# A change to a kernel

A Trainium2 kernel in raw Bass. Each change is traced through the code before it is run; then its result is given, and at the end why.

## The kernel

This version passes the check below. Parts that the changes do not touch are left out, as marked.

~~~python
from contextlib import ExitStack
import numpy as np
import concourse.bass as bass
from concourse import mybir
F32 = mybir.dt.float32
F16 = mybir.dt.float16
BF16 = mybir.dt.bfloat16
I32 = mybir.dt.int32
U32 = mybir.dt.uint32
ALU = mybir.AluOpType
ACT = mybir.ActivationFunctionType
AX = mybir.AxisListType
RMAX = bass.bass_isa.ReduceOp.max
P = 128
EPS = 1e-5
PASSES = ((0, 0), (0, 1), (1, 0))
def decoder_layer(nc, t_in, out):
    x_d, ctx_d = t_in["x"], t_in["ctx_4096"]
    NB, S, D = x_d.shape
# ... lines 20 to 24 left out
    KC = D // P
    HC = HD // P
    GB = 4
    NG = NB // GB
    TG = GB * S
    NT = NB * S
# ... lines 31 to 33 left out
    TT = NT // P
    HALF = 512
    CP = [min(P, CTX - c * P) for c in range(-(-CTX // P))]
    CC = len(CP)
    XS = 1024.0
    QZ = GU * FF // 8 // 64
    assert NG == 4 and NB % GB == 0 and TG <= 512 and D == 2 * HALF and NI % 2 == 0 and TT % 2 == 0 and KC == 8 and LASTC == P // 2
# ... lines 41 to 46 stand in the diff
    idx_d = nc.dram_tensor("index_scratch", (2 * D + FF,), BF16).ap()
    seld_d = nc.dram_tensor("down_selection_scratch", (NI, P, P), BF16).ap()
    with ExitStack() as ctx:
        def sem(name):
            return ctx.enter_context(nc.semaphore(name))
# ... lines 52 to 54 left out
        arena = sb("arena", [P, ARENA // 4], F32)
        def carve(byte, shape, dt):
            size = {F32: 4, I32: 4, U32: 4, F16: 2, BF16: 2}[dt]
            n = int(np.prod(shape)) * size
            assert byte % 4 == 0 and n % 4 == 0 and byte + n <= ARENA, (byte, n)
            v = arena[:, byte // 4:(byte + n) // 4]
            if dt is not F32:
                v = v.bitcast(dt)
            if len(shape) == 2:
                v = v.rearrange("p (a b) -> p a b", b=shape[1])
            elif len(shape) == 3:
                v = v.rearrange("p (a b c) -> p a b c", b=shape[1], c=shape[2])
            elif len(shape) == 4:
                v = v.rearrange("p (a b c d) -> p a b c d", b=shape[1], c=shape[2], d=shape[3])
            return v
        at_x2t = 0
        at_tab = at_x2t + KC * NT * 4
        at_rest = at_tab + 4 * 2 * D + 2 * FP + 2 * 2 * D
        at_xs = at_rest
        at_xt = at_xs + 2 * D * 4
        at_yo = at_xt + KC * TG * 4
        at_gt = at_yo + 2 * D * 4
        at_m = at_gt + KC * TG * 4
# ... lines 78 to 81 left out
        x2t = carve(at_x2t, [2, KC, NT], F16)
        wk = carve(at_x2t, [KC, D], F32)
        wq = [carve(at_x2t + KC * D * 4 + i * KC * P * 4, [KC, P], F32) for i in range(2)]
        sel = [carve(at_tab + m * 4 * P, [2, P], BF16) for m in range(2)]
        tabc = [carve(at_tab + 8 * P + s * 8 * P, [2, 2 * P], BF16) for s in range(2)]
        selc = carve(at_tab + 24 * P, [P], BF16)
# ... lines 88 to 93 stand in the diff
        gtp = carve(at_gt, [2, KC, TG], F16)
        acc_u = carve(at_ctxt, [D], F32)
        part = carve(at_ctxt + 4 * D, [D], F32)
        acc_v = carve(at_ub, [D], F32)
        qkt = carve(at_gt, [2 * HC, TG], F32)
        pr = carve(at_gt + 2 * HC * TG * 4, [GB, S], F32)
        pt = carve(at_gt + (2 * HC + 1) * TG * 4, [GB, S], F32)
        otp = carve(at_gt + (2 * HC + 2) * TG * 4, [2, HC, TG], F16)
        m32 = carve(at_m - 8 * D, [KC, D], F32)
        mp = carve(at_m, [KC, 2, D], F16)
        wqkv = carve(at_m - 2 * 3 * HD * 4, [KC, 3 * HD], F32)
        wqp = carve(at_m, [KC, 2, 3 * HD], F16)
        wo = carve(at_xs, [HC, D], F32)
        wop = carve(at_m + KC * 3 * HD * 4, [HC, 2, D], F16)
        xs = carve(at_ctx, [GB, D], F32)
        v_sb = carve(at_ctx + GB * D * 4, [GB, HD], F32)
# ... lines 110 to 116 stand in the diff
        pt3 = carve(at_pt3, [2, CC, S], F16)
        u_b = carve(at_ub, [D], F32)
# ... lines 119 to 162 left out
        ident = sb("ident", [P, P], F32)
# ... lines 164 to 191 left out
        psum = ctx.enter_context(nc.psum_tensor("psum", [P, 8 * 512], F32))
        bk = [psum[:, i * 512:(i + 1) * 512] for i in range(8)]
# ... lines 194 to 206 left out
        s_yout = [sem(f"rows_out{i}") for i in range(2)]
        s_xt = sem("xT_in_psum"); s_xh = sem("xT_hi_ready"); s_xl = sem("xT_lo_ready")
        s_wm = sem("weight_max_step"); s_wr = sem("weight_max_all"); s_wf1 = sem("weight_factor_step")
        s_wph = sem("wqkv_hi_ready"); s_wpl = sem("wqkv_lo_ready"); s_woh = sem("wo_hi_ready")
# ... lines 211 to 218 stand in the diff
        s_ub = sem("u_rows_in_psum"); s_pv = sem("bqbk_parts"); s_pu = sem("bqWk_parts"); s_uc = sem("Wqbk_parts")
        s_mm = sem("m_max_step"); s_mf = sem("m_max_all"); s_fs = sem("m_factor_step"); s_mh = sem("m_hi_ready")
# ... lines 221 to 223 left out
        s_s = sem("scores_in_psum"); s_v = sem("v_in_psum"); s_ve = sem("v_copied")
# ... lines 225 to 227 left out
        s_w = sem("attn_in_psum"); s_xb = sem("residual_plus_bo"); s_y = sem("sum_ready")
        s_st = sem("stats_ready"); s_seen = sem("stats_seen"); s_ag = sem("mean_var_ready")
        s_eps = sem("var_eps_ready")
        s_rstd = sem("rstd_ready"); s_n = sem("rows_normalised")
        s_wk = sem("wk_in"); s_wq = [sem(f"wq_in{i}") for i in range(2)]
        s_m = sem("m_in_psum"); s_me = sem("m_copied"); s_v2 = sem("v2_in_psum"); s_v2e = sem("v2_copied")
        s_tin = [sem(f"table_input{i}_in") for i in range(3)]; s_t = sem("table_step"); s_amx = sem("scale_max_all")
        s_tabo = sem("tables_out")
        s_cx = [sem(f"ctx_chunk{c}_in") for c in range(CC)]
        s_ct = sem("ctxT_in_psum"); s_cta = sem("ctxT_even_copied"); s_ctd = sem("ctxT_odd_copied")
        s_g = sem("g_in_psum"); s_ge = sem("g_copied"); s_re = sem("row_term_ready")
# ... lines 239 to 243 left out
        s_y3 = sem("sum3_ready"); s_x2t = sem("x2T_in_psum"); s_hi = sem("x2T_hi_ready"); s_lo = sem("x2T_lo_ready")
# ... lines 245 to 256 left out
        def rows(ap, n):
            return ap[bass.ds(n * S, S), :]
# ... lines 259 to 269 left out
        def known(n, limit):
            return isinstance(n, int) and n < limit
        def batches(g, has):
            for b in range(GB):
                n = g * GB + b
                yield b, n, (lambda k, b=b: has or b + k < GB)
# ... lines 276 to 279 left out
        T = {}
        @block.vector
# ... lines 282 to 287 stand in the diff
            dve.sem_inc(s_hl, 1)
            dve.sem_inc(s_hh, 1)
            dve.sem_inc(s_lo, 1)
            def norm_stats(y, k, summed, first):
# ... lines 292 to 295 left out
                dve.wait_ge(s_st, 2 * k + 2)
                dve.sem_inc(s_seen, 1)
# ... lines 298 to 303 stand in the diff
                dve.tensor_scalar(y, y, mv[0:n, 0:1], rstd[0:n, :], ALU.subtract, ALU.mult).then_inc(done, 1)
            def x_lo(g, places):
                for k in places:
                    c = KC - 1 - k
                    dve.wait_ge(s_xh, KC * g + k + 1)
                    dve.scalar_tensor_tensor(xtp[:, 1, c, :], bk[xt_bank[k % 4]][:, 0:TG], fx, xtp[:, 0, c, :],
                                             ALU.mult, ALU.subtract).then_inc(s_xl, 1)
# ... lines 311 to 337 left out
            def self_attention(g, more, beside=()):
                if more:
# ... lines 340 to 345 stand in the diff
                dve.tensor_reduce(mx1[0:S, :], bk[2][0:S, 0:TG].rearrange("p (b k) -> p b k", b=GB), AX.X,
                                  ALU.max, negate=True).then_inc(s_mx, 1)
# ... lines 348 to 356 left out
                for p in range(2):
                    dve.wait_ge(s_v, 2 * g + p + 1)
# ... lines 359 to 363 left out
                dve.tensor_copy(pt[0:S, :, :], bk[4][0:S, 0:TG].rearrange("p (b k) -> p b k", b=GB)).then_inc(s_pte, 1)
                if more:
                    x_lo(g + 1, range(KC // 2))
                for c in range(HC):
                    dve.wait_ge(s_oh, HC * g + c + 1)
                    dve.scalar_tensor_tensor(otp[:, 1, c, :], bk[3 - c][:, 0:TG], fo, otp[:, 0, c, :], ALU.mult,
                                             ALU.subtract).then_inc(s_ol, 1)
# ... lines 371 to 376 left out
                for b in range(GB):
# ... lines 378 to 389 stand in the diff
                ins.then_inc(s_t, 1)
# ... lines 391 to 477 left out
            def wo_split():
# ... lines 479 to 485 left out
                for c in range(HC):
                    dve.wait_ge(s_woh, c + 1)
                    dve.scalar_tensor_tensor(wop[:, c, 1, :], wo[:, c, :], fww[:, 1:2], wop[:, c, 0, :], ALU.mult,
                                             ALU.subtract).then_inc(s_wol, 1)
# ... lines 490 to 502 left out
            for k in range(KC):
                c = KC - 1 - k
                dve.wait_ge(s_wph, k + 1)
                dve.scalar_tensor_tensor(wqp[:, c, 1, :], wqkv[:, c, :], fww[:, 0:1], wqp[:, c, 0, :], ALU.mult,
                                         ALU.subtract).then_inc(s_wpl, 1)
# ... lines 508 to 512 left out
            group_factors(0)
            self_attention(0, True)
# ... lines 515 to 527 stand in the diff
                dve.wait_ge(s_xr3[b % 2], slot_fills(n, b))
                dve.wait_ge(s_yout[b % 2], 16 * NB // 2 + slot_fills(n, b))
                if not known(n, 2):
                    dve.wait_ge(s_x2t, 2 * (n - 1))
                dve.tensor_tensor_reduce(yo[0:S, b % 2, :], xr3[0:S, b % 2, :], u_b[0:S, :], 1.0, 0.0,
# ... lines 533 to 555 left out
            def context_largest(n):
                dve.wait_ge(s_cr, n + 1)
                dve.tensor_reduce(pwc, rows_of_max[0 if known(n, 2) else 1], AX.X, ALU.max).then_inc(s_cf, 1)
            def context_factor(n, b, undo=True):
                k = [1]
                def step(ins):
                    ins.then_inc(s_cf, 1)
                    k[0] += 1
                    dve.wait_ge(s_cf, 4 * n + k[0])
                dve.wait_ge(s_cf, 4 * n + 1)
# ... lines 566 to 581 left out
            def x2t_lo(n):
                for j in range(2):
                    dve.wait_ge(s_hi, 2 * n + j + 1)
                    dve.scalar_tensor_tensor(x2t[:, 1, 4 * j:4 * j + 4, bass.ds(n * S, S)],
                                             bk[j][:, 0:TG].rearrange("p (a t) -> p a t", a=4), XS,
                                             x2t[:, 0, 4 * j:4 * j + 4, bass.ds(n * S, S)],
                                             ALU.mult, ALU.subtract).then_inc(s_lo, 1)
            def add_attended(n, b):
# ... lines 590 to 596 left out
                for h in range(2):
                    cols = slice(h * HALF, (h + 1) * HALF)
                    dve.wait_ge(s_at, 2 * n + h + 1)
                    dve.scalar_tensor_tensor(y[:, cols], bk[6 + h][0:S, :], rc3[0:S, b:b + 1],
                                             xr3[0:S, b % 2, cols], ALU.mult, ALU.add).then_inc(s_y3, 1)
# ... lines 602 to 607 left out
            def cross_attention(g, more):
                for b, n, has in batches(g, more):
                    softmax_in(n, b)
                    if not known(n, 1):
                        normalise(n - 1, (b + 1) % 2, n + 2 if has(2) else None)
                    else:
                        context_max(n + 2, 0)
                    if has(1):
                        context_t(n + 1)
                    if has(2):
                        context_max(n + 2, 1)
                    probs_lo(n)
                    if has(2):
                        context_max(n + 2, 2)
                    add_attended(n, b)
                    if has(2):
                        context_largest(n + 2)
                        context_factor(n + 2, (b + 2) % GB)
                    if has(2):
                        context_lo(n + 2, (b + 2) % GB, 0)
                    if has(1):
# ... lines 629 to 636 stand in the diff
                        context_lo(n + 2, (b + 2) % GB, 2)
            k = [0]
# ... lines 639 to 641 left out
                dve.wait_ge(s_fs, k[0])
            def largest_of_m(lo, hi, to):
# ... lines 644 to 660 stand in the diff
                context_max(1, c)
            largest_of_m(5, 7, 1)
# ... lines 663 to 679 left out
            for c in reversed(range(KC)):
                dve.wait_ge(s_mh, KC - c)
                dve.scalar_tensor_tensor(mp[:, c, 1, :], m32[:, c, :], fm, mp[:, c, 0, :], ALU.mult,
                                         ALU.subtract).then_inc(s_ml, 1)
# ... lines 684 to 721 left out
            def hidden(i, t):
# ... lines 723 to 737 left out
                cols = slice(t * TG, (t + 1) * TG)
# ... lines 739 to 760 left out
            with dve.Fori(0, TT // 2) as e:
                for s in range(2):
# ... lines 763 to 765 left out
                    for c in range(2):
                        cols = slice(c * HALF, (c + 1) * HALF)
# ... lines 768 to 773 left out
        def _(pool):
# ... lines 775 to 793 left out
            def self_attention(g, more, largest=True):
                if more and largest:
                    x_largest(g + 1)
                for b in range(GB):
                    if b + 1 < GB:
                        add_bo(g, b + 1)
                    elif more:
                        add_bo(g + 1, 0)
                    inverse_std(g * GB + b, S)
# ... lines 803 to 843 left out
            def g_lo(k, y, q):
                t = slice(q * 2 * S, (q + 1) * 2 * S)
                pool.wait_ge(s_ge, k + 1)
                pool.tensor_tensor(gtp[:, 1, y, t], g_f, gtp[:, 0, y, t], ALU.subtract).then_inc(s_gl, 1)
            def cross_attention(g, more):
                for b, n, has in batches(g, more):
                    if not known(n, 1):
                        inverse_std(NB + n - 1, S)
                    if has(2):
                        for k in range(4):
                            g_lo(KC + 4 * n + k, 4 * (b % 2) + k, 1 - b // 2)
# ... lines 855 to 863 left out
            def low_part(q, dst, kind):
# ... lines 865 to 868 left out
                pool.tensor_tensor(dst[1], src, dst[0], ALU.subtract).then_inc(s_wl, 1)
# ... lines 870 to 876 left out
            with pool.Fori(0, NI // 2 - 1) as e:
# ... lines 878 to 881 left out
            with pool.Fori(NLN, NLN + TT) as k:
                inverse_std(k, P)
        @block.scalar
        def _(act):
            act.sem_inc(s_me, 2)
            def x_hi(g, places):
# ... lines 888 to 899 stand in the diff
                        act.activation(wop[:, c, 0, :], wo[:, c, :], ACT.Identity, scale=fww[:, 1:2]).then_inc(s_woh, 1)
                act.wait_ge(s_nm, g + 1)
                for b in range(GB):
                    act.activation(pr[0:S, b, :], bk[2][0:S, b * S:(b + 1) * S], ACT.Exp, scale=HD ** -0.5,
                                   bias=nm1[0:S, b:b + 1], accum_out=rs1[0:S, b:b + 1]).then_inc(s_exp, 1)
                if more:
                    act.wait_ge(s_xf1, 4 * g + 8)
                    x_hi(g + 1, range(KC // 2))
                for c in range(HC):
                    act.wait_ge(s_o, HC * g + c + 1)
# ... lines 910 to 915 stand in the diff
            for k in range(KC):
# ... lines 917 to 919 left out
                act.activation(wqp[:, c, 0, :], wqkv[:, c, :], ACT.Identity, scale=fww[:, 0:1]).then_inc(s_wph, 1)
            act.wait_ge(s_bias, 32)
            self_attention(0, True)
            with act.Fori(1, NG - 1) as g:
                self_attention(g, True)
            self_attention(NG - 1, False)
            wq_v = t_in["L0_xattn_Wq"].rearrange("(p c) x -> p c x", c=KC)
            def m_chunk(e, i, more):
                act.wait_ge(s_m, 2 * e + i + 1)
                if more:
                    act.wait_ge(s_uc, 4 * (2 * e + i) + 1)
# ... lines 931 to 942 stand in the diff
                               scale=kg, bias=v2s[:, y:y + 1])
                if not known(k, 1):
                    act.wait_ge(s_gl, k)
                act.activation(g_f, bk[2 + y % 2][:, 0:2 * S], ACT.Identity, scale=kg,
                               bias=v2s[:, y:y + 1]).then_inc(s_ge, 1)
            def context_t(n, chunks):
                for c in chunks:
                    act.wait_ge(s_ct, KC * n + c + 1)
                    act.activation(cxt[:, :, c, :], bkh[ct_bank[c % 4]][:, :, 0:CTX], ACT.Identity).then_inc(s_cta, 1)
            def context_hi(n, b, c):
                if c == 0:
                    act.wait_ge(s_cf, 4 * n + 4)
                act.activation(cxp[b % 2][0:CP[c], 0, c, :], cx[0:CP[c], c, :], ACT.Identity,
                               scale=fc[0:CP[c], b:b + 1]).then_inc(s_ch, 1)
            def x2t_hi(n):
                for j in range(2):
                    act.wait_ge(s_x2t, 2 * n + j + 1)
                    act.activation(x2t[:, 0, 4 * j:4 * j + 4, bass.ds(n * S, S)],
                                   bk[j][:, 0:TG].rearrange("p (a t) -> p a t", a=4),
                                   ACT.Identity, scale=XS).then_inc(s_hi, 1)
# ... lines 963 to 967 left out
            def cross_attention(g, more):
                for b, n, has in batches(g, more):
                    if has(1):
                        context_t(n + 1, CT_ACT[:4])
                    act.wait_ge(s_lm, n + 1)
                    act.activation(sp_[0:S, 0:CTX], sp_[0:S, 0:CTX], ACT.Exp, bias=nm3[0:S, :],
                                   accum_out=rs3[0:S, b:b + 1]).then_inc(s_ex3, 1)
                    if has(2):
                        g_out(KC + 4 * n, 4 * (b % 2), 1 - b // 2)
                    if has(1):
                        context_t(n + 1, CT_ACT[4:5])
                    probs_hi(n)
                    if has(1):
                        context_t(n + 1, CT_ACT[5:])
                    if has(2):
                        g_out(KC + 4 * n + 1, 4 * (b % 2) + 1, 1 - b // 2)
                        g_out(KC + 4 * n + 2, 4 * (b % 2) + 2, 1 - b // 2)
                        act.wait_ge(s_at, 2 * n + 2)
# ... lines 986 to 1009 stand in the diff
            act.wait_ge(s_v2, 1)
            act.activation(v2, bk[6][:, 0:KC], ACT.Identity)
            act.activation(c0[0:S, :], bk[6][0:S, KC:KC + 1], ACT.Identity).then_inc(s_v2e, 1)
# ... lines 1013 to 1015 left out
            for c in reversed(range(KC)):
                if c < KC - 2:
                    act.wait_ge(s_ml, KC - 2 - c)
                act.activation(mp[:, c, 0, :], m32[:, c, :], ACT.Identity, scale=fm).then_inc(s_mh, 1)
# ... lines 1020 to 1034 left out
            def high_part(q, dst, kind):
# ... lines 1036 to 1039 left out
                act.activation(dst, src, ACT.Identity).then_inc(s_wh, 1)
            def hidden(i, t):
# ... lines 1042 to 1045 left out
                act.activation(g_act[0:n, :], bk[t % 2][0:n, 0:TG], ACT.Silu, scale=inv_g[0:n, :]).then_inc(s_si, 1)
                if joint:
                    act.activation(up_c[0:n, :], bk[t % 2][P - n:P, 0:TG], ACT.Identity).then_inc(s_uo, 1)
# ... lines 1049 to 1051 left out
                act.activation(h_st[0:n, 0, t * TG:(t + 1) * TG], h_f[0:n, :], ACT.Identity).then_inc(s_hh, 1)
# ... lines 1053 to 1073 left out
        def _(pe):
            def transposed_rows(g, places):
                for k in places:
# ... lines 1077 to 1081 left out
                    for b in range(GB):
                        mm = pe.transpose(bk[xt_bank[k % 4]][:, b * S:(b + 1) * S], xs[0:S, b, KC - 1 - k::KC],
                                          ident[0:S, 0:S])
                    mm.then_inc(s_xt, 1)
            def product(out, pairs, last=None):
                for k, (a, r) in enumerate(pairs):
                    mm = pe.matmul(out, a, r, start=(k == 0), stop=(k == len(pairs) - 1))
                return mm
            pe.wait_ge(s_const, 4)
            def self_attention(g, more):
                pe.wait_ge(s_xl, KC * (g + 1))
                if known(g, 1):
                    for c in reversed(range(KC)):
                        pe.wait_ge(s_wpl, KC - c)
                        for f in range(2):
                            for w, a in PASSES:
                                mm = pe.matmul(bk[2 + f][:, 0:TG], wqp[:, c, w, f * P:(f + 1) * P], xtp[:, a, c, :],
# ... lines 1099 to 1115 left out
                for b in range(GB):
                    t = slice(b * S, (b + 1) * S)
                    mm = product(bk[2][0:S, t], [(qkt[:, c, t], qkt[:, HC + c, t]) for c in range(HC)])
                mm.then_inc(s_s, 1)
                for b in range(1, GB):
                    mm = v_rows(b)
                    if b % 2:
                        mm.then_inc(s_v, 1)
                pe.wait_ge(s_p, g + 1)
                pe.wait_ge(s_ve, 2 * g + 1)
                for b in range(GB):
                    mm = pe.transpose(bk[4][0:S, b * S:(b + 1) * S], pr[0:S, b, :], ident[0:S, 0:S])
                mm.then_inc(s_pt, 1)
# ... lines 1129 to 1132 left out
                for c in range(HC):
                    for b in range(GB):
                        mm = product(bk[3 - c][:, b * S:(b + 1) * S],
                                     [(v_sb[0:S, b, c * P:(c + 1) * P], pt[0:S, b, :])])
                    mm.then_inc(s_o, 1)
# ... lines 1138 to 1140 left out
                for b in range(GB):
                    if b == 1 and more:
                        pe.wait_ge(s_xl, KC * (g + 2))
                    for h in range(2):
                        if b > 1:
                            pe.wait_ge(s_y, 2 * (g * GB + b - 2) + h + 1)
                        if known(g * GB + b, 1):
# ... lines 1148 to 1152 left out
            self_attention(0, True)
            with pe.Fori(1, NG - 1) as g:
# ... lines 1155 to 1167 stand in the diff
                for h in range(2):
                    mm = product(bk[2 * i + h], [(wq[i][:, c, :], wk[:, c, h * HALF:(h + 1) * HALF])
                                                 for c in range(KC)])
                mm.then_inc(s_m, 1)
            def largest_of_context(n):
                pe.wait_ge(s_cm, n + 1)
                pe.matmul(rows_of_max[0 if known(n, 2) else 1], cm1[:, 0:1].to_broadcast([P, P]), ident[:],
                          start=True, stop=True).then_inc(s_cr, 1)
            with pe.Fori(0, KC // 2 - 1) as e:
                for i in range(2):
# ... lines 1178 to 1191 stand in the diff
            for y in range(KC):
                pe.matmul(bk[6][:, y:y + 1], acc_v[:, y * P:(y + 1) * P], ones[:], start=True, stop=True)
            pe.matmul(bk[6][0:S, KC:KC + 1], pc[:, 0:1].to_broadcast([P, S]), ones[:], start=True, stop=True).then_inc(s_v2, 1)
            pe.wait_ge(s_uc, 4 * KC)
            for h in range(2):
                mm = pe.matmul(psum[0:S, 2048 + h * HALF:2048 + (h + 1) * HALF], ones[:].to_broadcast([P, S]),
                               acc_u[:, h * HALF:(h + 1) * HALF], start=True, stop=True)
            mm.then_inc(s_ub, 1)
            def g_chunk(y, q):
                product(bk[2 + y % 2][:, 0:2 * S],
                        [(mp[:, c, w, y * P:(y + 1) * P], xtp[:, a, c, q * 2 * S:(q + 1) * 2 * S])
                         for c in range(KC) for w, a in PASSES]).then_inc(s_g, 1)
            def context_t(n, b, chunks=range(KC)):
                if chunks[0] == 0:
                    pe.wait_ge(s_cl, CC * (n + 1))
                for c in chunks:
                    if c == 2 and known(n, 1):
                        pe.wait_ge(s_v2e, 1)
                        pe.wait_ge(s_cf, 4 + 1)
                    elif c == 2 and not known(n, 2):
                        pe.wait_ge(s_y3, 2 * (n - 1))
# ... lines 1213 to 1219 left out
                    for l in range(2):
                        for r in range(CC):
                            mm = pe.transpose(bkh[ct_bank[c % 4]][:, l, r * P:r * P + CP[r]],
                                              cxp[b % 2][0:CP[r], l, r, c * P:(c + 1) * P], ident_h[0:CP[r], 0:CP[r]])
                    mm.then_inc(s_ct, 1)
# ... lines 1225 to 1232 left out
            def probs_t(n):
                pe.wait_ge(s_ex3, n + 1)
                for r in range(CC):
                    mm = pe.transpose(bk[4][0:CP[r], r * P:r * P + S], sp_[0:S, r * P:r * P + CP[r]],
                                      ident[0:S, 0:S])
                mm.then_inc(s_pt3, 1)
# ... lines 1239 to 1243 left out
            def x2_transposed(n, b):
                pe.wait_ge(s_n, NB + n + 1)
                for j in range(2):
                    for a in range(4):
                        mm = pe.transpose(bk[j][:, a * S:(a + 1) * S], yo[0:S, b % 2, 4 * j + a::KC],
                                          ident[0:S, 0:S])
                    mm.then_inc(s_x2t, 1)
            def cross_attention(g, more):
                for b, n, has in batches(g, more):
# ... lines 1253 to 1260 stand in the diff
                            pe.wait_ge(s_cf, 4 * (n + 1) + 1)
                        g_chunk(4 * (b % 2), 1 - b // 2)
                    if has(1):
                        context_t(n + 1, (b + 1) % GB, range(KC // 2))
                    if has(2):
                        pe.wait_ge(s_ge, KC + 4 * n)
                        g_chunk(4 * (b % 2) + 1, 1 - b // 2)
                    if has(1):
                        context_t(n + 1, (b + 1) % GB, range(KC // 2, KC))
                    probs_t(n)
                    if has(2):
                        pe.wait_ge(s_ge, KC + 4 * n + 1)
                        g_chunk(4 * (b % 2) + 2, 1 - b // 2)
                    if has(1):
                        context_t_out(n + 1)
                    attended(n, b)
                    if has(2):
                        pe.wait_ge(s_ge, KC + 4 * n + 3)
# ... lines 1279 to 1287 stand in the diff
                        x2_transposed(n - 1, (b + 1) % 2)
# ... lines 1289 to 1294 stand in the diff
                    for w, a in PASSES:
                        mm = pe.matmul(bk[2 + y][:, 0:2 * S], mp[:, c, w, y * P:(y + 1) * P], xtp[:, a, c, 0:2 * S],
                                       start=(c == KC - 1 and (w, a) == PASSES[0]),
                                       stop=(c == 0 and (w, a) == PASSES[-1]))
                    if c == 0:
                        mm.then_inc(s_g, 1)
# ... lines 1301 to 1304 left out
            cross_attention(0, True)
            with pe.Fori(1, NG - 1) as g:
                cross_attention(g, True)
# ... lines 1308 to 1311 left out
            def gather_strips(q, pieces):
                free_banks(q)
                for j in range(8):
# ... lines 1315 to 1317 left out
                    for m, table, lo, hi in pieces:
# ... lines 1319 to 1322 left out
                        mm = pe.matmul(to, sel[m][rows_, k, :], of, start=True, stop=True)
                mm.then_inc(s_ga, 1)
# ... lines 1325 to 1330 left out
            def gather_down(q, i):
                pe.wait_ge(s_sc, 16 * (i + 1))
                free_banks(q)
                for h in range(2):
                    for k, base in enumerate((2048, 3072)):
                        rows_ = slice(64 * k, 64 * k + 64)
                        mm = pe.matmul(psum[:, base + h * HALF:base + (h + 1) * HALF], selc[rows_, :],
                                       tab_d[rows_, h * HALF:(h + 1) * HALF], start=True, stop=True)
                mm.then_inc(s_ga, 1)
            def chunk(i, s, e, more):
                pe.wait_ge(s_wl, 3 * i + 1)
                last, joint = known(i, NI) and i == NI - 2, is_last(i)
                for t in range(4):
                    cols = slice(t * TG, (t + 1) * TG)
# ... lines 1345 to 1392 left out
        def _(sp):
            wqkv_v = t_in["L0_attn_Wqkv"].rearrange("(p c) f -> p c f", c=KC)
            for b in range(GB):
                sp.dma_start(xs[0:S, b, :], rows(x_rows, b)).then_inc(s_xs[b], 16)
# ... lines 1397 to 1415 left out
            for n in range(2):
                sp.dma_start(xr[0:S, n, :], rows(x_rows, n)).then_inc(s_xr[n], 16)
# ... lines 1418 to 1423 left out
            def load_group(g):
# ... lines 1425 to 1430 stand in the diff
                for b in range(GB):
                    if more or b + 2 < GB:
                        sp.wait_ge(s_y, 2 * (g * GB + b + 1))
# ... lines 1434 to 1441 stand in the diff
                sp.dma_start(idx_d[m * D:(m + 1) * D].rearrange("(p c) -> p c", p=P),
                             x_bf[0][:, m * KC:(m + 1) * KC]).then_inc(s_ixo, 16)
            sp.dma_start(idx_d[2 * D:].rearrange("(p c) -> p c", p=64), x_bf[1][0:64, 0:NX[1]]).then_inc(s_ixo, 16)
            self_attention(NG - 2, False, True)
# ... lines 1446 to 1458 left out
            for m in range(2):
                sp.dma_start(tabr_d[m, 3 * GU:, :].rearrange("g n -> (g n)").rearrange("(p c) -> p c", p=64),
# ... lines 1461 to 1471 stand in the diff
            def load_ctx(n, c):
# ... lines 1473 to 1479 left out
            def next_ctx(n):
                for c in range(CC):
# ... lines 1482 to 1513 stand in the diff
                        load_chunk(1, 1, P)
                    sp.wait_ge(s_n, NB + n + 1)
                    sp.dma_start(rows(x2_d, n), yo[0:S, b % 2, :]).then_inc(s_yout[b % 2], 16)
            def load_chunk(i, s, w):
# ... lines 1518 to 1521 left out
                for r in range(4):
                    for lo, hi in ((0, 3 * GU), (3 * GU, 4 * GU)):
# ... lines 1524 to 1532 stand in the diff
                sp.dma_start(wbuf[2].bitcast(I32)[0:w, :], rows8.unsqueeze(1).to_broadcast([w // 8, 8, D])).then_inc(s_qd, 16)
# ... lines 1534 to 1561 left out
            sp.wait_ge(s_yout[(NB - 1) % 2], 16 * (NB + 1))
            sp.wait_ge(s_lo, 2 * NB + 1)
# ... lines 1564 to 1619 left out
~~~

## The check

Each version is built for the chip and then run in the instruction-level simulator with its race detector on. The run must end, and the outputs must be finite and agree with the reference within bounds. A version can fail by a data race, a semaphore race, a deadlock, NaN or inf, wrong values, a read of memory that it has not written, or a refusal by the build. The simulator fills memory that was never written with NaN and refuses most reads of bytes that still belong to an earlier tile. The race detector takes semaphore waits and drains, with what follows from them, as order. Queue order serves between TensorE's matmuls and transposes, except in the row-tile case below; on another engine it does not order a compute instruction's write after an earlier compute instruction's read, whatever the distance. It also counts as data races, when nothing orders them, two engines on one PSUM bank and 32-partition quadrant, reads included; two matmuls from different row tiles of one tiling mode into one bank and quadrant; and two Pool instructions in which different Q7 cores both read or both write the same 16 partitions, the cores being counted from each operand's start partition. A wait on an engine's compute instruction covers its earlier compute instructions. Most reads of SBUF or PSUM bytes last written under another tensor's name are refused, padding included.

## Change 1, to the kernel above

~~~diff
--- before.py
+++ after.py
@@ -41,6 +41,7 @@
     assert 4 * GU == 32 and 3 * GD <= 64 and GD <= 32 and FF // 8 * GU == 64 * QZ and GU * FF % P == 0 and FF % 64 == 0
     x1_d = nc.dram_tensor("x1_scratch", (NT, D), F32).ap()
     x2_d = nc.dram_tensor("x2_scratch", (NT, D), F32).ap()
+    x1p_d = nc.dram_tensor("x1_parts_scratch", (NT, 2 * D), F16).ap()
     h_d = nc.dram_tensor("h_scratch", (TT, P, NI, 2, P), F16).ap()
     tabr_d = nc.dram_tensor("table_scratch", (2, 4 * GU, FF), BF16).ap()
     dtab_d = nc.dram_tensor("down_table_scratch", (4 * GD, D), BF16).ap()
@@ -88,6 +89,7 @@
         tab_d = carve(at_tab + 28 * P, [D], BF16)
         xr3 = carve(at_tab + 28 * P + 2 * D, [2, D], F32)
         g_f = carve(at_tab + 28 * P + 10 * D, [2 * S], F32)
+        x1p = carve(at_tab + 28 * P + 2 * D, [2, 2, D], F16)
         assert at_tab + 28 * P + 10 * D + 8 * S <= at_rest
         yo = carve(at_yo, [2, D], F32)
         xtp = carve(at_xt, [2, KC, TG], F16)
@@ -110,7 +112,6 @@
         bo_b = carve(at_ctx + (GB + 1) * D * 4, [D], F32)
         vb_b = carve(at_ctx + (GB + 2) * D * 4, [HD], F32)
         xr = carve(at_ctxt, [2, D], F32)
-        xs3 = carve(at_xs, [2, D], F32)
         cx = carve(at_ctx, [CC, D], F32)
         cxp = [carve(at_ctx + (1 + i) * CC * D * 4, [2, CC, D], F16) for i in range(2)]
         cxt = carve(at_ctxt, [2, KC, CTX], F16)
@@ -211,8 +212,9 @@
         s_wol = sem("wo_lo_ready")
         s_xm = sem("x_max_ready"); s_xr1 = sem("x_max_all"); s_xf1 = sem("x_factor_step")
         s_gf = sem("group_factor_step"); s_ko = sem("output_factor")
-        s_x1t = sem("x1T_in_psum"); s_x1h = sem("x1T_hi_ready"); s_x1l = sem("x1T_lo_ready")
-        s_xs3 = [sem(f"x1_rows_in{i}") for i in range(2)]; s_xr3 = [sem(f"x1_residual_in{i}") for i in range(2)]
+        s_x1h = sem("x1_hi_ready"); s_x1l = sem("x1_lo_ready")
+        s_x1o = [sem(f"x1_parts_out{i}") for i in range(2)]; s_x1t = [sem(f"x1T_half{q}_in") for q in range(2)]
+        s_xr3 = [sem(f"x1_residual_in{i}") for i in range(2)]
         s_ch = sem("ctx_hi_ready"); s_cl = sem("ctx_lo_ready"); s_cm = sem("ctx_max_ready")
         s_cr = sem("ctx_max_rows_in_psum"); s_cs = sem("ctx_max_step"); s_cf = sem("ctx_factor_step"); s_ixo = sem("safe_indices_out")
         s_sc = sem("down_selection_in"); s_selo = sem("down_selection_out")
@@ -282,6 +284,7 @@
         def _(dve):
             for i in range(2):
                 dve.sem_inc(s_yout[i], 16)
+                dve.sem_inc(s_x1o[i], 16)
                 dve.sem_inc(s_ho[i], 32)
                 dve.sem_inc(s_fin[i], 16)
             dve.sem_inc(s_hf, 2)
@@ -298,6 +301,10 @@
                 dve.bn_aggr(mv[0:n, :], st[0:n, :]).then_inc(s_ag, 1)
                 dve.wait_ge(s_ag, k + 1)
                 dve.tensor_scalar(ve[0:n, :], mv[0:n, 1:2], EPS, None, ALU.add).then_inc(s_eps, 1)
+            def x1_lo(n, b):
+                dve.wait_ge(s_x1h, n + 1)
+                dve.scalar_tensor_tensor(x1p[0:S, b % 2, 1, :], yo[0:S, b % 2, :], XS, x1p[0:S, b % 2, 0, :],
+                                         ALU.mult, ALU.subtract).then_inc(s_x1l, 1)
             def norm_apply(y, k, done):
                 n = y.shape[0]
                 dve.wait_ge(s_rstd, k + 1)
@@ -340,6 +347,8 @@
                     x_max(g + 1)
                 if known(g, 1):
                     wo_split()
+                else:
+                    x1_lo(g * GB - 1, GB - 1)
                 for work in beside:
                     work()
                 dve.wait_ge(s_s, g + 1)
@@ -378,12 +387,16 @@
                     n = g * GB + b
                     dve.wait_ge(s_xb, n + 1)
                     dve.wait_ge(s_yout[b % 2], 16 * (2 * g + b // 2 + 1))
+                    if not known(n, 2):
+                        dve.wait_ge(s_x1l, n - 1)
                     for h in range(2):
                         cols = slice(h * HALF, (h + 1) * HALF)
                         dve.wait_ge(s_w, 2 * n + h + 1)
                         dve.scalar_tensor_tensor(yo[0:S, b % 2, cols], bk[4 + 2 * (b % 2) + h][0:S, :], ko[0:S, :],
                                                  xr[0:S, b % 2, cols], ALU.mult, ALU.add).then_inc(s_y, 1)
                     norm_stats(yo[0:S, b % 2, :], n, s_y, 2 * n + 1)
+                    if b:
+                        x1_lo(n - 1, b - 1)
                     norm_apply(yo[0:S, b % 2, :], n, s_n)
             steps = [0]
             def step(ins):
@@ -515,13 +528,6 @@
             self_attention(1, True, (table_rows,))
             self_attention(2, True, (table_parts,))
             self_attention(NG - 1, False, (select,))
-            def x1t_lo(m, b, bank):
-                cols = slice(b * S, (b + 1) * S)
-                for j in range(2):
-                    dve.wait_ge(s_x1h, 2 * m + j + 1)
-                    dve.scalar_tensor_tensor(xtp[:, 1, 4 * j:4 * j + 4, cols],
-                                             bk[bank + j][:, 0:TG].rearrange("p (a t) -> p a t", a=4), XS,
-                                             xtp[:, 0, 4 * j:4 * j + 4, cols], ALU.mult, ALU.subtract).then_inc(s_x1l, 1)
             def slot_fills(n, b):
                 return 8 * (n - b % 2) + 16
             def row_term(n, b):
@@ -629,8 +635,6 @@
                         row_term(n + 1, (b + 1) % GB)
                     if has(2):
                         context_lo(n + 2, (b + 2) % GB, 1)
-                    if more:
-                        x1t_lo(n + GB, b, 6)
                     if not known(n, 1):
                         x2t_lo(n - 1)
                     if has(2):
@@ -644,17 +648,14 @@
                 dve.wait_ge(s_me, 2 + hi)
                 factor_step(dve.tensor_reduce(mgp[:, to:to + 1], m32[:, lo:hi, :].rearrange("p a b -> p (a b)"), AX.X,
                                               ALU.max, apply_absolute_value=True))
+            x1_lo(NB - 1, GB - 1)
             factor_step(dve.memset(cmx, 0.0))
             factor_step(dve.memset(cmx[:, CC:], LOW))
             for c in range(CC):
                 context_max(0, c)
             context_largest(0)
             context_factor(0, 0, False)
-            x1t_lo(0, 0, 4)
-            x1t_lo(1, 1, 6)
             largest_of_m(0, 5, 0)
-            x1t_lo(2, 2, 4)
-            x1t_lo(3, 3, 6)
             for c in range(CC):
                 context_lo(0, 0, c)
             for c in range(CC):
@@ -888,12 +889,18 @@
                 for k in places:
                     act.wait_ge(s_xt, KC * g + k + 1)
                     act.activation(xtp[:, 0, KC - 1 - k, :], bk[xt_bank[k % 4]][:, 0:TG], ACT.Identity, scale=fx).then_inc(s_xh, 1)
+            def x1_hi(n, b, filled):
+                act.wait_ge(s_n, n + 1)
+                act.wait_ge(s_x1o[b % 2], 16 * filled)
+                act.activation(x1p[0:S, b % 2, 0, :], yo[0:S, b % 2, :], ACT.Identity, scale=XS).then_inc(s_x1h, 1)
             def self_attention(g, more):
                 act.wait_ge(s_gf, 5 * g + 5)
                 for f in range(2 * HC):
                     act.wait_ge(s_qk, 2 * HC * g + f + 1)
                     act.activation(qkt[:, f, :], bk[2 + f % 2][:, 0:TG], ACT.Identity, scale=kq,
                                    bias=bqk[:, f:f + 1]).then_inc(s_qke, 1)
+                    if f == 0 and not known(g, 1):
+                        x1_hi(g * GB - 1, GB - 1, 2 * g)
                 if known(g, 1):
                     act.wait_ge(s_wf1, T["fwo"])
                     for c in range(HC):
@@ -910,6 +917,8 @@
                     act.activation(otp[:, 0, c, :], bk[3 - c][:, 0:TG], ACT.Identity, scale=fo).then_inc(s_oh, 1)
                 if more:
                     x_hi(g + 1, range(KC // 2, KC))
+                for b in range(GB - 1):
+                    x1_hi(g * GB + b, b, 2 * g + b // 2 + 1)
             act.wait_ge(s_xf1, 4)
             x_hi(0, range(KC))
             act.wait_ge(s_wf1, T["fw"])
@@ -931,12 +940,6 @@
                     act.dma_start(wq[i], wq_v[:, :, bass.ds((2 * e + 2 + i) * P, P)]).then_inc(s_wq[i], 16)
                 act.activation(m32[:, bass.ds(2 * e + i, 1), :].rearrange("p a b -> p (a b)"),
                                psum[:, i * 1024:(i + 1) * 1024], ACT.Identity).then_inc(s_me, 1)
-            def x1t_hi(m, b, bank):
-                for j in range(2):
-                    act.wait_ge(s_x1t, 2 * m + j + 1)
-                    act.activation(xtp[:, 0, 4 * j:4 * j + 4, b * S:(b + 1) * S],
-                                   bk[bank + j][:, 0:TG].rearrange("p (a t) -> p a t", a=4),
-                                   ACT.Identity, scale=XS).then_inc(s_x1h, 1)
             def g_out(k, y, q):
                 act.wait_ge(s_g, k + 1)
                 act.activation(gtp[:, 0, y, q * 2 * S:(q + 1) * 2 * S], bk[2 + y % 2][:, 0:2 * S], ACT.Identity,
@@ -986,24 +989,15 @@
                         context_hi(n + 2, (b + 2) % GB, 0)
                         g_out(KC + 4 * n + 3, 4 * (b % 2) + 3, 1 - b // 2)
                         context_hi(n + 2, (b + 2) % GB, 1)
-                    if more:
-                        x1t_hi(n + GB, b, 6)
                     if not known(n, 1):
                         x2t_hi(n - 1)
                     if has(2):
                         context_hi(n + 2, (b + 2) % GB, 2)
+            x1_hi(NB - 1, GB - 1, NB // 2)
             with act.Fori(0, KC // 2 - 1) as e:
                 for i in range(2):
                     m_chunk(e, i, True)
-            x1t_hi(0, 0, 4)
-            x1t_hi(1, 1, 6)
-            for i in range(2):
-                act.wait_ge(s_yout[i], 16 * (NB // 2 + 1))
-            for m in (2, 3):
-                act.dma_start(xs3[0:S, m % 2, :], x1_d[m * S:(m + 1) * S, :]).then_inc(s_xs3[m % 2], 16)
             m_chunk(KC // 2 - 1, 0, False)
-            x1t_hi(2, 2, 4)
-            x1t_hi(3, 3, 6)
             for c in range(CC):
                 context_hi(0, 0, c)
             m_chunk(KC // 2 - 1, 1, False)
@@ -1155,13 +1149,6 @@
                 self_attention(g, True)
             self_attention(NG - 1, False)
             pe.wait_ge(s_wk, 48)
-            def x1_transposed(m, b, bank):
-                pe.wait_ge(s_xs3[b % 2], 8 * (m - b % 2) + 16)
-                for j in range(2):
-                    for a in range(4):
-                        mm = pe.transpose(bk[bank + j][:, a * S:(a + 1) * S],
-                                          xs3[0:S, b % 2, (4 * j + a) * P:(4 * j + a + 1) * P], ident[0:S, 0:S])
-                    mm.then_inc(s_x1t, 1)
             def m_chunk(e, i):
                 pe.wait_ge(s_wq[i], 16 * (e + 1))
                 pe.wait_ge(s_me, 2 * e + i + 1)
@@ -1178,14 +1165,8 @@
                     m_chunk(e, i)
             largest_of_context(0)
             for i in range(2):
-                if i:
-                    pe.wait_ge(s_x1l, 4)
-                x1_transposed(2 * i, 2 * i, 4)
-                if i == 0:
-                    pe.wait_ge(s_cf, 1)
-                x1_transposed(2 * i + 1, 2 * i + 1, 6)
                 m_chunk(KC // 2 - 1, i)
-            pe.wait_ge(s_x1l, 2 * GB)
+            pe.wait_ge(s_cf, 1)
             largest_of_context(1)
             pe.wait_ge(s_pv, 5)
             pe.wait_ge(s_pu, 2 * KC)
@@ -1253,8 +1234,8 @@
                     if known(n, 1):
                         context_t_out(0)
                     logits(n, b)
-                    if not known(n, 1):
-                        pe.wait_ge(s_x1l, 2 * (n + GB) if more else 2 * NB)
+                    if has(2) and b % 2 == 0:
+                        pe.wait_ge(s_x1t[1 - b // 2], 32 * (g + 1 + b // 2))
                     if has(2):
                         pe.wait_ge(s_ge, KC + 4 * n - 1)
                         if not known(n, 1):
@@ -1279,9 +1260,6 @@
                         largest_of_context(n + 2)
                     if has(2):
                         g_chunk(4 * (b % 2) + 3, 1 - b // 2)
-                    if more:
-                        pe.wait_ge(s_y3, 2 * (n + 1))
-                        x1_transposed(n + GB, b, 6)
                     if not known(n, 1):
                         if not known(n, 2):
                             pe.wait_ge(s_lo, 2 * (n - 1) + 1)
@@ -1289,6 +1267,7 @@
             pe.wait_ge(s_me, KC + 2)
             pe.wait_ge(s_ih, 1)
             context_t(0, 0)
+            pe.wait_ge(s_x1t[0], 32)
             for c in reversed(range(KC)):
                 pe.wait_ge(s_ml, KC - c)
                 for y in range(2):
@@ -1425,6 +1404,12 @@
                 sp.wait_ge(s_xt, KC * g)
                 for b in range(GB):
                     sp.dma_start(xs[0:S, b, :], rows(x_rows, g * GB + b)).then_inc(s_xs[b], 16)
+            def store_parts(n, s):
+                sp.wait_ge(s_x1l, n + 1)
+                sp.dma_start(rows(x1p_d, n), x1p[0:S, s, :, :].rearrange("p l d -> p (l d)")).then_inc(s_x1o[s], 16)
+            def load_x1t(m, b):
+                sp.dma_start_transpose(xtp.rearrange("p l k t -> p (l k) t")[:, :, b * S:(b + 1) * S],
+                                       rows(x1p_d, m)).then_inc(s_x1t[b // 2], 16)
             def self_attention(g, rows_next, more):
                 if rows_next:
                     load_group(g + 2)
@@ -1434,8 +1419,11 @@
                         sp.dma_start(xr[0:S, b % 2, :], rows(x_rows, g * GB + b + 2)).then_inc(s_xr[b % 2], 16)
                     sp.wait_ge(s_n, g * GB + b + 1)
                     sp.dma_start(rows(x1_d, g * GB + b), yo[0:S, b % 2, :]).then_inc(s_yout[b % 2], 16)
+                    if b or not known(g, 1):
+                        store_parts(g * GB + b - 1, (b + 1) % 2)
             load_group(1)
-            with sp.Fori(0, NG - 2) as g:
+            self_attention(0, True, True)
+            with sp.Fori(1, NG - 2) as g:
                 self_attention(g, True, True)
             sp.wait_ge(s_t, T["idx"])
             for m in range(2):
@@ -1461,11 +1449,14 @@
                              z_bf[0][64 * m:64 * m + 64, :]).then_inc(s_tabo, 16)
             sp.dma_start(dtab_d[3 * GD:, :].rearrange("g n -> (g n)").rearrange("(p c) -> p c", p=P),
                          z_bf[1]).then_inc(s_tabo, 16)
+            for i in range(2):
+                sp.wait_ge(s_x1o[i], 16 * (GB // 2 + 1))
+            sp.wait_ge(s_v, 2 * NG)
+            for m in range(GB):
+                load_x1t(m, m)
             self_attention(NG - 1, False, False)
             for i in range(2):
                 sp.wait_ge(s_yout[i], 16 * (NB // 2 + 1))
-            def load_rows(m, b):
-                sp.dma_start(xs3[0:S, b % 2, :], rows(x1_d, m)).then_inc(s_xs3[b % 2], 16)
             def load_residual(n, b):
                 sp.dma_start(xr3[0:S, b % 2, :], rows(x1_d, n)).then_inc(s_xr3[b % 2], 16)
             ctx_rows = ctx_d.rearrange("b s d -> (b s) d")
@@ -1482,32 +1473,31 @@
                     if not (isinstance(n, int) and n == 0):
                         sp.wait_ge(s_cl, CC * (n - 1) + c + 1)
                     load_ctx(n, c)
-            for m in range(2):
-                load_rows(m, m)
             next_ctx(0)
+            store_parts(NB - 1, (NB - 1) % 2)
             sp.wait_ge(s_t, T["sel"])
             sp.dma_start(seld_d.rearrange("i q c -> q i c"), sel_w.rearrange("p (i c) -> p i c", c=P)).then_inc(s_selo, 16)
             sp.wait_ge(s_tabo, 16 * 12)
             sp.dma_start(tab_d[0:3 * GD, :], dtab_d[0:3 * GD, :]).then_inc(s_tin[2], 16)
             sp.dma_start(tab_d[64:64 + GD, :], dtab_d[3 * GD:, :]).then_inc(s_tin[2], 16)
+            for i in range(2):
+                sp.wait_ge(s_x1o[i], 16 * (NB // 2 + 1))
             for n in range(2):
                 load_residual(n, n)
             next_ctx(1)
-            for m in range(4, 6):
-                sp.wait_ge(s_x1t, 2 * m - 2)
-                load_rows(m, m % 2)
             next_ctx(2)
             def cross_attention(g, loop):
                 for b in range(GB):
                     n = g * GB + b
+                    if loop and b % 2 == 0:
+                        sp.wait_ge(s_g, KC + 4 * n)
+                        for k in range(2):
+                            load_x1t(n + GB + k, b + k)
                     if loop or n + 2 < NB:
                         sp.wait_ge(s_y3, 2 * (n + 1))
                         load_residual(n + 2, (b + 2) % GB)
                     if loop or n + 3 < NB:
                         next_ctx(n + 3)
-                    if loop or n + 6 < NB:
-                        sp.wait_ge(s_x1t, 2 * n + 10)
-                        load_rows(n + 6, (b + 2) % GB)
                     if known(n, NB) and n == NB - 1:
                         sp.wait_ge(s_l, NB)
                         load_chunk(0, 0, P)
@@ -1524,9 +1514,8 @@
                         at = 0 if lo == 0 else P
                         sp.dma_start(tabc[s][32 * r + lo:32 * r + hi, :, at:at + w],
                                      tabr_d[:, lo:hi, bass.ds(i * P, w)].rearrange("m g c -> g m c")).then_inc(s_tc[s], 16)
-            with sp.Fori(0, NG - 2) as g:
+            with sp.Fori(0, NG - 1) as g:
                 cross_attention(g, True)
-            cross_attention(NG - 2, False)
             cross_attention(NG - 1, False)
             def load_down(i, w):
                 rows8 = t_in["L0_ffn_down_qweight"][bass.ds(i * (P // 8), w // 8), :]
~~~

### Trace

1. The diff, in order.
   - DRAM adds `x1p_d` (NT, 2D) F16. SBUF adds `x1p` [2,2,D] F16 on the bytes of `xr3`; `xs3` goes.
   - Semaphores: `s_x1o[2]` is new, `s_x1t` becomes a pair counted by DMA, and `s_xs3` goes.
   - DVE: `x1_lo` in the self-attention groups and once after them; `x1t_lo` goes.
   - ACT: `x1_hi`; `x1t_hi` and the `xs3` loads go.
   - PE: `x1_transposed` (banks 4 to 7) and its waits go; waits on `s_cf` and `s_x1t` are added.
   - SP: `store_parts`, `load_x1t`, group 0 peeled, row loads removed, and the last loop now runs to NG-1.

2. Do the operands and layout hold? `x1p` takes 2*2*1024*2 = 8192 bytes, exactly the span of `xr3`, and both are views of `arena`, so no tensor name changes. The store writes a row as (l d), 2048 halves. `load_x1t` writes `xtp` viewed as [128, 16, S], so column l*1024 + k*128 + p lands at partition p, part l, chunk k. The old transposes took `(4 * j + a) * P` contiguous columns for chunk 4j+a, which is the same map. Scale XS and the two parts are unchanged. The Trainium skill's DMA engines page allows the transpose from SP, 2-byte, into SBUF, 32-byte aligned, with a partition multiple of 16; S itself is not printed. All transposes issue from SP, so there is no second transposing stream among the printed lines.

3. Slot counts on `s_x1o`. DVE preloads 16. `x1_hi(g*GB+b, b, 2g+b//2+1)`: n=0 and n=1 ask 16; n=2 asks 32, so store 0 must be complete. For n=3, issued in group 1, `2*g` = 2 asks 32: store 1. n=4 asks 48: stores 0 and 2. The last, n=15, asks 16*8 = 128: preload plus stores 1,3,...,13, seven of them. Each store follows the `x1_hi` that waited on the full previous count, so no two stores of a slot are in flight together. The increments cannot be confused.

4. Is `yo` protected? DVE rewrites slot b%2 for n after `s_x1l >= n-1`, which means `x1_lo(n-2)` is complete. That instruction waited on `s_x1h >= n-1`, which covers ACT's read. For n=4, 3 is needed and `x1_lo(2)` ran at b=3 of group 0. For n=5, 4 is needed and `x1_lo(3)` runs at the head of group 1. At the end, `x1_lo(14)` and `x1_lo(15)` read `yo`, and `row_term` writes it later on the same engine, where queue order gives nothing. The chain is `s_x1l` → `store_parts` → `s_x1o >= 144` → `load_residual` → `s_xr3`, which `row_term` awaits. That orders both.

5. Can the self-attention cycle lock? In group g DVE waits at `x1_lo(4g-1)` for ACT, which runs it after the first `qkt` copy. ACT needs `s_n >= 4g`, done by DVE in group g-1, and store 4g-3, made by SP at b=2 of group g-1. Inside a group, DVE at b=1 runs `x1_lo(n-1)` before `norm_apply(n)`. ACT's `x1_hi(4g)` needs only `s_n` of batch 4g, already applied. `x1_hi(4g+2)` needs store 4g, which SP makes at b=1 after `s_n` of 4g+1; no step needs 4g+2. The next group's x_hi precedes these on ACT. For n=13, `s_x1o[1] >= 112` needs store 11, the b=0 store of SP's last group; nothing before it needs n=13.

6. First transposes: SP waits `s_x1o[i] >= 48` (rows 0 to 3 stored) and `s_v >= 8`. `s_v` rises at b=1 and b=3, so 8 is the last `v_rows` of group 3, and PE's earlier reads of `xtp` are covered. Does this stop SP while group 3 needs it? Residual rows 12 and 13 were issued in `self_attention(NG-2, False, True)`, `xs` is loaded, and store 9 is done, so `x1_hi(11)` asking 96 is met. PE reaches `v_rows` without SP's last group.

7. `xtp` in cross-attention. PE before the first g chunks waits `s_x1t[0] >= 32`: m=0,1, columns 0 to 2S. At b=0 of group g it reads half 1 and asks 32*(g+1); at b=2 it reads half 0 of the next group and asks 32*(g+2). SP at b=0 waits `s_g >= KC+4n`. With n=4, that is KC+16, so the chunks of n=2,3 that read half 0 are done; then m=8,9 are written. At n=6, KC+24 covers n=4,5 on half 1. At g=3 PE's b=0 asks 128 on half 1: m=2,3, 6,7, 10,11, 14,15, eight loads of 16. b=2 has `has(2)` false. Counts agree, and the wider Fori(0, NG-1) supplies groups 1 to 3.

8. Liveness there: SP leaves batch n-1 after `s_n >= NB+n`, given by DVE's normalise in batch n, after `logits(n)`. The chunks that `s_g` asks for are earlier on PE. PE's wait concerns a half loaded two batches before, so no circle forms.

9. Removed waits. PE lost `s_y3 >= 2*(n+1)` and `s_x1l`, which also kept banks 6 and 7 apart from `add_attended`. `context_t(n+1)` at c==2 still asks `s_y3 >= 2n`, and it precedes `attended(n)`. Batch 15 has no such call; the lines of `attended` are left out, but that group never had `x1_transposed` before either, so its removed wait was only `s_x1l`, irrelevant to batch 14's reads. Before the first context, `s_cf >= 1` covers DVE's read of `rows_of_max`. Banks 4 to 7 from self-attention are covered because `s_cm` comes from DVE after its reads.

10. `x1p` against `xr3`: `load_residual(0)` follows `s_x1o >= 144` on both slots, so all stores have read. The remaining question is what held bytes at_tab+28P+2D onward earlier, during table building and `wq`. `x1p` now occupies them from group 0. Carves at lines 119 to 162 and the value of S (does `wq[1]` reach past at_tab?) are left out. `tab_d`, just below, is loaded with no printed wait on `s_m`, which suggests that `wq` ends before the table area, but the table scratch stays undecided.

11. Weighing: no printed line yields a fault. The riskiest access is the transpose into `xtp`, closed by `sp.wait_ge(s_g, KC + 4 * n)` and, the first time, `sp.wait_ge(s_v, 2 * NG)`. The residual risk is the earlier lifetime of the `x1p` bytes, which would show as a data race. The forecast is a pass.

Verdict before the run: it passes the check (chance of passing: 69 in 100).

### Result

The version passed the check. It also gave the right result on a Trainium2 chip.

## Why change 1 passed

A near version failed with a data race:

~~~text
RaceCondition: Single-core race (core 0)
WRITE(arena) without proper synchronization with prior op READ(arena) which is DVE instruction #86, but this WRITE is only synchronized with DVE instructions through #85.
Prior Instruction I-254 : DVE TensorScalarPtr wait:S[x1_hi_ready]>=1 out=[dt.float16@arena_set+32512:[[103936, 112], [1, 1024]]] in=[dt.float32@arena_set+24448:[[51968, 112], [1, 1024]], 1024, dt.float16@arena_set+31488:[[103936, 112], [1, 1024]]] op0=AluOpType.mult reverse0=False op1=AluOpType.subtract reverse1=False apply_transpose=False is_tensor_scalar_addr=False is_scalar_tensor_tensor=True is_tensor_tensor_scan=False negate_second_output=False  update:S[x1_lo_ready]++1
[cut]
~~~

From that version to this one:

~~~diff
--- before.py
+++ after.py
@@ -388,4 +388,6 @@
                     dve.wait_ge(s_xb, n + 1)
                     dve.wait_ge(s_yout[b % 2], 16 * (2 * g + b // 2 + 1))
+                    if not known(n, 2):
+                        dve.wait_ge(s_x1l, n - 1)
                     for h in range(2):
                         cols = slice(h * HALF, (h + 1) * HALF)
~~~

The riskiest spot is `yo`, which has two slots. DVE runs `x1_lo(n - 1, b - 1)` inside batch n, reading the other slot, and in the next batch writes that slot with the residual sum. Both are DVE instructions, and by the check's stated rule queue order on that engine does not order a write after an earlier read.

The line that keeps it right is `dve.wait_ge(s_x1l, n - 1)`. By then `x1_lo(0)` to `x1_lo(n-2)` have incremented `s_x1l`, n-1 in all, so the read of the slot about to be rewritten is complete. For n=2 the wait is for 1, for n=4 it is for 3, and for n=5 it is for 4. Each `x1_lo` first waits on `s_x1h`, so the same wait also covers ACT's read in `x1_hi`.

The near version lacks only this wait. Its message names the unordered read, I-254, DVE #86, waiting `x1_hi_ready` >= 1. That is `x1_lo(0)`, with the float32 input in slot 0 of `yo`. The write is cut from the message; likely it is the n=2 sum into that slot, ordered only through #85. The existing `s_yout` wait covers the DMA's read of `yo`, not the later read by `x1_lo(0)`.

The trace in hindsight. The forecast was right. Step 4 decided it: `s_x1l >= n-1` means `x1_lo(n-2)` is complete, and its values 3 for n=4 and 4 for n=5 recount correctly.

Step 5 is false twice. "`x1_hi(4g)` needs only `s_n` of batch 4g" omits `s_x1o[0] >= 16*(2g+1)`, which for g>=1 needs store 4g-2, made at b=3 of group g-1. "no step needs 4g+2" is wrong too: `x1_lo(4g+2)` at b=3 waits `s_x1h >= 4g+3`. Neither makes a cycle.

Steps 2 and 10 left S open; the message's 112 partitions fit it, a multiple of 16. Step 10's guess holds: `wq` ends 40960 bytes in, before the table area at 57344. Its doubt about left-out carves is settled by the simulator for the checker. Step 9 partly rested on left-out `attended`.

To carry over. When a change adds a delayed read of a double-buffered row on the same DVE that later rewrites the slot, check that the rewrite is ordered after that read by a semaphore wait or a drain, or by what follows from them, with any count worked out for the first reuse and across the group boundary.
